# A change to a kernel

A Trainium2 kernel in raw Bass. Each change is traced through the code before it is run; then its result is given, and at the end why.

## The inputs

From the reference program:

~~~python
kernel_name = 'mk_xattn_seq_d4_seqx_r8_5ddc14'
~~~

The reference program's inputs, by name, type and shape:

~~~text
x: float32 [4, 256, 256]
ctx_2048: float32 [4, 256, 256]
mask_BxS2_bf1: bool [4, 256]
mask_BxS2_ik0: int32 [4, 256]
mask_Bx1xSxS2_ff0: float32 [4, 1, 256, 256]
L0_xattn_ln1_scale: float32 [256]
L0_xattn_ln1_offset: float32 [256]
L0_xattn_wq1: float32 [256, 2048]
L0_xattn_bq1: float32 [2048]
L0_xattn_wk1: float32 [256, 2048]
L0_xattn_bk1: float32 [2048]
L0_xattn_wv1: float32 [256, 2048]
L0_xattn_bv1: float32 [2048]
L0_xattn_wo1: float32 [2048, 256]
L0_xattn_bo1: float32 [256]
L0_xattn_bias_k1: float32 [1, 1, 16, 128]
L0_xattn_bias_v1: float32 [1, 1, 16, 128]
L0_xattn_ln2_scale: float32 [256]
L0_xattn_ln2_offset: float32 [256]
L0_xattn_wq2: float32 [256, 2048]
L0_xattn_bq2: float32 [2048]
L0_xattn_wk2: float32 [256, 2048]
L0_xattn_bk2: float32 [2048]
L0_xattn_wv2: float32 [256, 2048]
L0_xattn_bv2: float32 [2048]
L0_xattn_wo2: float32 [2048, 256]
L0_xattn_bo2: float32 [256]
L0_xattn_bias_k2: float32 [1, 1, 16, 128]
L0_xattn_bias_v2: float32 [1, 1, 16, 128]
L0_xattn_ln_mlp_scale: float32 [256]
L0_xattn_ln_mlp_offset: float32 [256]
L0_xattn_w_fc1: float32 [256, 1024]
L0_xattn_b_fc1: float32 [1024]
L0_xattn_w_fc2: float32 [1024, 256]
L0_xattn_b_fc2: float32 [256]
L1_xattn_ln1_w: float32 [256]
L1_xattn_ln1_b: float32 [256]
L1_xattn_q_w: float32 [256, 256]
L1_xattn_q_b: float32 [256]
L1_xattn_k_w: float32 [256, 256]
L1_xattn_k_b: float32 [256]
L1_xattn_v_w: float32 [256, 256]
L1_xattn_v_b: float32 [256]
L1_xattn_cproj_w: float32 [256, 256]
L1_xattn_cproj_b: float32 [256]
L1_xattn_ln2_w: float32 [256]
L1_xattn_ln2_b: float32 [256]
L1_xattn_fc_w: float32 [256, 1024]
L1_xattn_fc_b: float32 [1024]
L1_xattn_proj_w: float32 [1024, 256]
L1_xattn_proj_b: float32 [256]
L2_xattn_q_w: float32 [256, 256]
L2_xattn_q_b: float32 [256]
L2_xattn_kv_w: float32 [256, 512]
L2_xattn_kv_b: float32 [512]
L2_xattn_out_w: float32 [256, 256]
L2_xattn_out_b: float32 [256]
L2_xattn_postnorm_w: float32 [256]
L2_xattn_mlp_w1: float32 [256, 1024]
L2_xattn_mlp_b1: float32 [1024]
L2_xattn_mlp_w2: float32 [1024, 256]
L2_xattn_mlp_b2: float32 [256]
L3_xattn_Wq: float32 [256, 256]
L3_xattn_bq: float32 [256]
L3_xattn_Wk: float32 [256, 64]
L3_xattn_bk: float32 [64]
L3_xattn_Wv: float32 [256, 64]
L3_xattn_bv: float32 [64]
L3_xattn_Wo: float32 [256, 256]
L3_xattn_bo: float32 [256]
L3_xattn_gamma: float32 [256]
L3_xattn_beta: float32 [256]
~~~

## The kernel

This version passes the check below. Parts that the changes do not touch are left out, as marked.

~~~python
import math
from contextlib import ExitStack
import concourse.bass as bass
from concourse import mybir
F32 = mybir.dt.float32
F32R = mybir.dt.float32r
BF16 = mybir.dt.bfloat16
ALU = mybir.AluOpType
ACT = mybir.ActivationFunctionType
AX = mybir.AxisListType
NB = 4
TOK = 256
CH = 2048
# ... lines 14 to 25 left out
        self.engine, self.made = engine, {}
    def wait_ge(self, sem, value):
        if value > self.made.get(sem.name, 0):
            self.engine.wait_ge(sem, value)
            self.made[sem.name] = value
def f32(ap):
    return ap.bitcast(F32)
# ... lines 33 to 77 left out
def mm3(pe, o, wh, wl, xh, xl, first, last, skip=False):
    pe.matmul(o, wh, xh, start=first, stop=False, skip_group_check=skip)
    pe.matmul(o, wh, xl, start=False, stop=False, skip_group_check=skip)
    return pe.matmul(o, wl, xh, start=False, stop=last, skip_group_check=skip)
def ln_stats(dve, w, S, tag, k, src, scr, rms=False):
    st, mv, rs = scr["st"], scr["mv"], scr["rs"]
    dve.bn_stats(st[:, 0, :], src[:, 0, :])
    dve.bn_stats(st[:, 1, :], src[:, 1, :]).then_inc(S[tag + "_stats"])
    w.wait_ge(S[tag + "_stats"], k + 1)
    dve.bn_aggr(mv[:, 0, :], st[:, 0, :])
    dve.bn_aggr(mv[:, 1, :], st[:, 1, :]).then_inc(S[tag + "_moments"])
    if rms:
        w.wait_ge(S[tag + "_moments"], k + 1)
        dve.tensor_tensor(rs[:, 0:2], mv[:, :, 0], mv[:, :, 0], ALU.mult).then_inc(S[tag + "_square"])
        w.wait_ge(S[tag + "_square"], k - 19)
        dve.tensor_tensor(mv[:, :, 1], mv[:, :, 1], rs[:, 0:2], ALU.add).then_inc(S[tag + "_power"])
def ln_rsqrt(pool, w, S, tag, k, scr, eps, neghalf, rms=False):
    mv, rs = scr["mv"], scr["rs"]
# ... lines 96 to 99 left out
    w.wait_ge(S["neghalf"], 1)
    pool.tensor_scalar(rs[:, 2:4], mv[:, :, 1], eps, None, ALU.add).then_inc(S[tag + "_eps"])
    w.wait_ge(S[tag + "_eps"], k + 1)
    pool.tensor_tensor(rs[:, 4:6], rs[:, 2:4], neghalf, ALU.pow).then_inc(S[tag + "_rsqrt"])
def ln_norm(dve, w, S, tag, k, src, scr, rms=False):
    mv, rs, xn = scr["mv"], scr["rs"], scr["xn"]
# ... lines 106 to 114 left out
    return {"st": sb("bnst" + n, [128, 2, 6]), "mv": sb("bnmv" + n, [128, 2, 2]),
            "rs": sb("bnrs" + n, [128, 6]), "xn": sb("xn" + n, [128, 2, 256])}
# ... lines 117 to 158 left out
        self.nc, self.dram = nc, dram
        self.S = Sems(nc, top)
        self.pe, self.act, self.dve, self.pool, self.sp = nc.tensor, nc.scalar, nc.vector, nc.gpsimd, nc.sync
        self.pe_w, self.act_w, self.dve_w = Waits(nc.tensor), Waits(nc.scalar), Waits(nc.vector)
        self.pool_w, self.sp_w = Waits(nc.gpsimd), Waits(nc.sync)
        self.memory = Memory(nc, top)
        self.W, self.slot = {}, {}
# ... lines 166 to 182 left out
def piece_sp(c, k):
    S, r, p = c.S, k % 4, PIECES[k]
    c.sp_w.wait_ge(S["dve_split"], k - 3)
# ... lines 186 to 189 left out
    c.sp.dma_start(c.stage[:, r, :], src).then_inc(S[f"ld_piece{r}"], 16)
def piece_parts(c, k):
# ... lines 192 to 196 left out
    _, chunk, slot, j = p
# ... lines 198 to 200 left out
def piece_act(c, k):
    S, w = c.S, c.act_w
# ... lines 203 to 205 left out
    if p[0] == "w" and 8 <= p[1] < 16:
        w.wait_ge(S["pe_w"], 48 + 2 * p[2] + 2)
        w.wait_ge(S["pe_cst"], 1)
    if p[0] == "w" and 16 <= p[1] < 22:
        w.wait_ge(S["pe_w"], 112 + 2 * p[2] + 2)
        w.wait_ge(S["pe_cst"], 2)
    if p[0] == "w" and p[1] == 24:
        w.wait_ge(S["h_c"], 8)
    if scale != 1.0:
        c.act.activation(hi, src, ACT.Identity, scale=scale).then_inc(S["act_split"])
    else:
        c.act.copy(hi, src).then_inc(S["act_split"])
def piece_dve(c, k):
    S, w = c.S, c.dve_w
    src, hi, lo, scale = piece_parts(c, k)
    w.wait_ge(S["act_split"], k + 1)
    if scale != 1.0:
        c.dve.scalar_tensor_tensor(out=lo, in0=src, scalar=scale, in1=f32(hi), op0=ALU.mult,
                                   op1=ALU.subtract).then_inc(S["dve_split"])
    else:
        c.dve.tensor_tensor(lo, src, f32(hi), ALU.subtract).then_inc(S["dve_split"])
class Mlp:
# ... lines 228 to 241 left out
    def scr(self, c, b):
# ... lines 243 to 252 left out
def mlp_turn(c, s, b):
    S, w = c.S, c.pe_w
# ... lines 255 to 258 left out
    turn4(c.pe, s.M[b], s.scr(c, b)["xn"], c.ident).then_inc(S["m_hT"])
def mlp_high(c, s, b):
    c.act_w.wait_ge(c.S["m_hf"], 4 * s.m + b + 1)
    c.act.copy(s.tokens(c, b)[0], s.scr(c, b)["xn"][:]).then_inc(c.S["m_hhi"])
def mlp_rsqrt(c, s, b):
    ln_rsqrt(c.pool, c.pool_w, c.S, "ln", s.ln + b, s.scr(c, b), 1e-6 if s.rms else 1e-5, c.neghalf, s.rms)
def mlp_ahead_dve(c, s, b, x):
    S, dve, w, m, scr = c.S, c.dve, c.dve_w, s.m, s.scr(c, b)
# ... lines 267 to 282 left out
    elif x == "parts":
        h, l = s.tokens(c, b)
        w.wait_ge(S["m_hhi"], 4 * m + b + 1)
        dve.tensor_tensor(l, scr["xn"][:], f32(h), ALU.subtract).then_inc(S["m_hlo"])
def mlp_sp(c, s, prev, nxt):
    sp, w, S = c.sp, c.sp_w, c.S
    before_end(c, w, prev)
    sp.dma_start(s.b2[:], c.dram["rows"][s.row]).then_inc(S["ld_b2"], 16)
# ... lines 291 to 298 left out
def mlp_pe(c, s, prev, nxt):
    S, pe, w, m = c.S, c.pe, c.pe_w, s.m
    ca, cb = 16 + {0: 0, 1: 3, 2: 6}[m], 16 + {0: 1, 1: 4, 2: 7}[m]
    def fc1(i):
        g, f = i // 8, i % 8
        W = c.W[s.wa]
        w.wait_ge(S["dve_split"], chunk_done(ca, 2 + f // 4))
        w.wait_ge(S["m_hlo"], 4 * m + 2 * g + 2)
        if i < 2:
# ... lines 308 to 310 left out
            else:
                w.wait_ge(S["t_mx"], prev.o["mx"] + prev.all("mx"))
# ... lines 313 to 319 left out
    def fc2(i):
        g, f = i // 8, i % 8
        W = c.W[s.wb]
        w.wait_ge(S["m_gl"], 16 * m + i + 1)
        w.wait_ge(S["dve_split"], chunk_done(cb, f // 2))
        if f == 0:
# ... lines 326 to 331 left out
            else:
                w.wait_ge(S["t_ex"], prev.o["ex"] + prev.all("ex"))
                if g == 1:
                    w.wait_ge(S["t_os"], prev.o["os"] + prev.all("os"))
                    w.wait_ge(S["h_y"], 4 * prev.l)
# ... lines 337 to 342 left out
    for i in range(17):
# ... lines 344 to 350 left out
        for b, x in NORMS.get(i, ()):
            if x == "turn":
                if b == 2 and m == 0:
                    w.wait_ge(S["dve_ot"], NI)
                elif b == 2:
                    w.wait_ge(S["t_rows"], prev.o["g"] + prev.all("g"))
# ... lines 357 to 360 left out
    S, act, w, m = c.S, c.act, c.act_w, s.m
    def gelu(i):
        f, I = i % 8, 16 * m + i
# ... lines 364 to 381 left out
    S, dve, w, m = c.S, c.dve, c.dve_w, s.m
    def gelu_parts(i):
        I = 16 * m + i
# ... lines 385 to 414 left out
    S, pool, w, m = c.S, c.pool, c.pool_w, s.m
# ... lines 416 to 436 left out
def before_end(c, w, prev):
    if prev is None:
        attn_end(c, w)
    else:
        w.wait_ge(c.S["t_pv"], prev.o["pv"] + prev.all("pv"))
        w.wait_ge(c.S["t_os"], prev.o["os"] + prev.all("os"))
def mlp_end(c, w, m):
    S = c.S
# ... lines 445 to 448 left out
    if m:
        w.wait_ge(S["h_y"], 4 * m)
        w.wait_ge(S["h_xb"], 4 * m)
# ... lines 452 to 466 left out
        self.OTh, self.OTl = sb("OTh", [128, 256], F32R), sb("OTl", [128, 256], F32R)
        self.nm, self.ls, self.rl = (sb(n, [128, 4, 2]) for n in ("nm", "ls", "rl"))
# ... lines 469 to 474 left out
        self.scr = c.scr
        self.accB, self.S0, self.S1, self.QKB, self.VB, self.PTB, self.OTB, self.MISC = c.B
def attn_sp(c, s):
    S, sp, w, dram = c.S, c.sp, c.sp_w, c.dram
# ... lines 479 to 482 left out
    sp.dma_start(c.ident[:], dram["ident"]).then_inc(S["ld_ident"], 16)
    sp.dma_start(c.cols[:], dram["cols"]).then_inc(S["ld_cols"], 16)
    for k in range(4):
        piece_sp(c, k)
    sp.dma_start(s.bo[:], dram["rows"][ROWS["bo0"]]).then_inc(S["ld_bo"], 16)
# ... lines 488 to 492 left out
    sp.dma_start(s.bo[:], dram["rows"][ROWS["bo1"]]).then_inc(S["ld_bo"], 16)
    for k in range(40, 92):
        piece_sp(c, k)
def attn_pe(c, s, nxt):
    S, pe, w = c.S, c.pe, c.pe_w
    def warm(n):
        for _ in range(n):
            pe.matmul(s.QKB[:, 0:256], c.units[:, 0:128], c.units[:], start=True, stop=True)
    def turn_x(n):
# ... lines 502 to 506 left out
        turn4(pe, s.MISC, s.scr["xn"], c.ident).then_inc(S["pe_hT"])
    def queries_keys(i):
        a, b, h = dec(i)
        ch, p, o = 8 * a + h // 2, h // 2, (h % 2) * 128
        n, W = 4 * a + b, c.W[h // 2]
# ... lines 512 to 525 left out
    def values(i):
        a, b, h = dec(i)
        p, t = h // 2, i % 2
        W = c.W[p]
# ... lines 530 to 543 left out
        for t, bank in enumerate((s.S0, s.S1)):
# ... lines 545 to 565 left out
    def project(i):
        a, b, h = dec(i)
        n, p = i // 16, h // 2
        W, o = c.W[p], 1536 + (h % 2) * 256
# ... lines 570 to 577 left out
        m.then_inc(S["pe_w"])
# ... lines 579 to 594 left out
    def value_biases(a):
# ... lines 596 to 599 left out
        for h in range(16):
            W, o = c.W[h // 2], 1536 + (h % 2) * 256
# ... lines 602 to 604 left out
    w.wait_ge(S["units"], 1)
# ... lines 606 to 637 left out
def attn_act(c, s, nxt):
    S, act, w = c.S, c.act, c.act_w
    def tokens_high(n):
        w.wait_ge(S["dve_hf"], n + 1)
        w.wait_ge(S["pe_qk"], 16 * (n - 1))
        act.copy(c.hTh[:, :, (n % 2) * 256:(n % 2) * 256 + 256], s.scr["xn"][:]).then_inc(S["act_hhi"])
# ... lines 644 to 656 left out
        for t, bank in enumerate((s.S0, s.S1)):
# ... lines 658 to 661 left out
    def values(i):
        w.wait_ge(S["pe_v"], i // 2 + 1)
        w.wait_ge(S["pe_o"], i - 3)
        act.copy(s.Vh[:, (i // 2) % 2], s.VB[:]).then_inc(S["act_v"])
    def probs(i):
        w.wait_ge(S["pe_pT"], i + 1)
        w.wait_ge(S["pe_o"], i)
        act.copy(s.PTh[:], s.PTB[:]).then_inc(S["act_pt"])
    def heads_out(i):
        w.wait_ge(S["pe_o"], i + 1)
        w.wait_ge(S["pe_w"], i)
        act.copy(s.OTh[:], s.OTB[:, 0:256]).then_inc(S["act_ot"])
    def turned_pb(n):
# ... lines 675 to 677 left out
        act.copy(s.pbT[0:32, :], s.MISC[0:32, 0:256]).then_inc(S["act_pbT"])
    def biases(a):
        w.wait_ge(S["pe_cst"], a + 1)
        w.wait_ge(S["pe_close"], 4 * a)
        act.copy(s.Cst[:], s.MISC[:, 0:256]).then_inc(S["act_cst"])
# ... lines 683 to 713 left out
def attn_dve(c, s, nxt):
    S, dve, w = c.S, c.dve, c.dve_w
# ... lines 716 to 727 left out
    def scaled(n):
        a = n // 4
        w.wait_ge(S["pe_hT"], n + 1)
        w.wait_ge(S["ld_cols"], 16)
        for d in range(2):
            m = dve.tensor_scalar(xn[:, d, :], s.MISC[:, d * 256:d * 256 + 256], c.col("ln_s", a, d),
                                  c.col("ln_o", a, d), ALU.mult, ALU.add)
        m.then_inc(S["dve_hf"])
    def tokens_low(n):
        w.wait_ge(S["act_hhi"], n + 1)
        x = slice((n % 2) * 256, (n % 2) * 256 + 256)
        dve.tensor_tensor(c.hTl[:, :, x], xn[:], f32(c.hTh[:, :, x]), ALU.subtract).then_inc(S["dve_hlo"])
# ... lines 740 to 743 left out
        for t, bank in enumerate((s.S0, s.S1)):
# ... lines 745 to 755 left out
    def values(i):
        j = (i // 2) % 2
        w.wait_ge(S["act_v"], i // 2 + 1)
        dve.tensor_tensor(s.Vl[:, j], s.VB[:].rearrange("p (a b) -> p a b", a=2), f32(s.Vh[:, j]),
                          ALU.subtract).then_inc(S["dve_v"])
    def sums(i):
# ... lines 762 to 764 left out
        dve.reciprocal(s.rl[:, r, :], s.ls[:, r, :]).then_inc(S["dve_rl"])
# ... lines 766 to 769 left out
    def heads_out(i):
        w.wait_ge(S["act_ot"], i + 1)
        dve.tensor_tensor(s.OTl[:], s.OTB[:, 0:256], f32(s.OTh[:]), ALU.subtract).then_inc(S["dve_ot"])
# ... lines 773 to 777 left out
    def value_biases(a):
# ... lines 779 to 789 left out
        dve.tensor_tensor(s.BVl[:], bvf, f32(s.BVh[:]), ALU.subtract).then_inc(S["dve_bv"])
# ... lines 791 to 805 left out
    for a in range(2):
        dve.tensor_scalar(s.bqs[:, a, :], c.col("bq", a, 0, 16), SC, None, ALU.mult).then_inc(S["dve_bqs"])
# ... lines 808 to 852 left out
    S, pool, w = c.S, c.pool, c.pool_w
# ... lines 854 to 899 left out
    S = c.S
# ... lines 901 to 911 left out
MEET = {1: (2, 2), 2: (2, 4), 3: (1, 1)}
KEPT = {1: 8, 2: 7, 3: 6}
TILE_COUNTS = {"s": (64, 128, 128), "mx": (64, 128, 256), "st": (64, 128, 128), "ex": (64, 128, 128),
               "pv": (16, 16, 32), "os": (16, 16, 32), "g": (16, 32, 32)}
IN_MLP = {1: {0: ["mask"], 4: ["maskrow"], 6: ["k0", "k1", "kh", "kl"], 7: ["v0", "v1", "va", "k_out", "mask_out"],
              8: ["stats"], 9: ["norm"], 10: ["turn", "scale"], 11: ["th", "tl"], 12: ["q0", "q1", "qh", "ql"],
              13: ["q_out"]},
          2: {0: ["mask"], 4: ["maskrow"], 6: ["k0", "k1", "kh", "kl"], 7: ["v0", "v1", "va", "k_out", "mask_out"],
              9: ["turn", "th", "tl"], 10: ["q0", "q1", "qh", "ql"], 11: ["q_out", "x0", "x1", "xh", "xl"],
              12: ["x_out", "v2", "v3", "vb"]},
          3: {3: ["mask"], 6: ["k0", "kh", "kl"], 7: ["v0", "v1", "va", "k_out"], 8: ["maskparts"],
              9: ["turn", "th", "tl"], 10: ["q0", "q1", "qh", "ql"], 11: ["q_out"]}}
IN_LAYER = {1: {0: ["mask", "k0", "stats"], 1: ["k1", "kh"], 2: ["kl", "norm"], 3: ["k_out", "maskrow"],
                4: ["turn", "scale", "mask_out"], 5: ["v0", "th"], 6: ["v1", "va", "tl"], 8: ["q0"], 9: ["q1", "qh"],
                10: ["ql"], 11: ["q_out"]},
            2: {0: ["mask", "turn", "th"], 1: ["tl", "maskrow"], 3: ["q0"], 4: ["q1", "qh"], 5: ["ql"], 7: ["k0"],
                8: ["k1", "kh"], 9: ["kl"], 11: ["x0"], 12: ["x1", "xh"], 13: ["xl"],
                16: ["mask_out", "q_out", "k_out", "x_out"], 22: ["v0"], 23: ["v1", "va"], 26: ["v2"],
                27: ["v3", "vb"]},
            3: {0: ["mask", "turn", "th", "tl"], 2: ["q0"], 3: ["q1", "qh", "ql"], 5: ["k0", "kh", "kl"],
                6: ["q_out", "k_out"], 8: ["v0", "v1", "va"], 10: ["maskparts"]}}
HELD = {1: ("kvtq", "ktvq"), 2: ("kvtqxw", "tqkxvw"), 3: ("kvtq", "tqkv")}
POSTS = {1: [["po0", "on0"], ["po1", "on1"], ["onT", "oth"], ["otl"], ["c0"], ["c1", "y"]],
# ... lines 935 to 940 stand in the diff
              2: {2: [(0, "stats")], 5: [(0, "norm")], 8: [(0, "turn"), (0, "scale")], 11: [(0, "parts")],
                  14: [(1, "stats")], 17: [(1, "norm")], 20: [(1, "turn"), (1, "scale")], 23: [(1, "parts")]}}
class Heads:
    def __init__(self, c, l, sl, n_x, Y):
        self.l, self.W, self.n_x, self.Y = l, c.W[sl], n_x, Y
        self.nh, self.d, self.nkv = nh, d, nkv = {1: (16, 16, 16), 2: (16, 16, 16), 3: (32, 8, 8)}[l]
        self.nkt = nkt = 4 if l == 2 else 2
        self.NK = 128 * nkt
        self.units = nkt // 2
        self.G, self.L = GROUP[l], LAG[l]
        self.NR, self.NV = RING[l]
        self.P, self.KP = nh // 2, nkv if l == 3 else nkv // 2
        self.N = NB * self.P
        self.WD = WIDTH[l]
        self.TB = 2 * self.P * self.units // self.WD
        self.T = NB * self.TB
        self.four = 4 * self.units // self.WD
        self.R = 3 * d + (0 if l == 3 else 1)
        self.rep, self.rp = nh // nkv, 2 if l == 3 else 1
        self.nm_t = 2 if l != 3 else 1
        self.ch = 16 + {1: 2, 2: 5, 3: 8}[l]
        self.o = {n: sum(k[:l - 1]) for n, k in TILE_COUNTS.items()}
        self.SB, self.STB, self.OB, self.MB, self.RB, self.PB = c.B[1:3], c.B[3:5], c.B[0], c.B[5], c.B[6], c.B[7]
        self.n_po = 2 * (nh // 16)
# ... lines 965 to 967 left out
    def take_batch(self, j):
        self.main = self.main if self.Q else self.c_tiles()
        sb = self.main
        if j < self.NR:
            self.Q[j] = sb("Q", [128, self.P, 256], F32R)
            self.K[j] = sb("K", [128, self.KP, self.NK], F32R)
        self.V[j] = sb("V", [128, self.nkt, self.nkv, 32])
    def take_first(self, c):
# ... lines 976 to 981 left out
        else:
            self.mask = c.dram[f"mask{self.l}"]
# ... lines 984 to 989 left out
    def take_rest(self, c):
# ... lines 991 to 994 left out
        self.PT = [sb("PT", [128, self.nkt, 256]) for _ in range(self.NPT)]
# ... lines 996 to 1003 left out
        self.OS = sb("OS", [128, 2, self.nh // 4, 256])
        self.On = sb("On", [128, 2, 256])
        self.rl = sb("rl", [128, 2, self.nh])
        self.OTh, self.OTl = sb("OTh", [128, 2, 256], F32R), sb("OTl", [128, 2, 256], F32R)
        if self.l == 3:
            self.gam, self.bet = sb("gam", [128, 256]), sb("bet", [128, 256])
            self.Yo = sb("Yo", [128, 2, 2, 256])
    def all(self, n):
        return TILE_COUNTS[n][self.l - 1]
    def during(self, i):
        return IN_MLP[self.l].get(i, ())
    def preps(self, n):
        b = n // self.TB + 1
        return (b, IN_LAYER[self.l].get(n % self.TB, ())) if 0 < b < NB else (0, ())
    def norms(self, n):
# ... lines 1019 to 1029 stand in the diff
        return range(self.WD * n, self.WD * n + self.WD) if 0 <= n < self.T else ()
    def pk(self, b):
# ... lines 1032 to 1037 stand in the diff
    def attends_at(self, n):
        off, parts = MEET[self.l]
        g, k = divmod(n - self.L - off + 1, self.four)
        m = self.nkt // parts
        return [(g - 1, m * k + e) for e in range(m)] if 0 < g <= self.N // 2 and k < parts else []
    def mx(self, i):
        return self.o["mx"] + i * (1 if self.l == 1 else 2)
def spread_done(c, w, l):
    S = c.S
# ... lines 1047 to 1060 left out
def ones_queries(c, s, j):
    if s.l != 3 and j < s.NR:
        c.act.copy(s.Q[j][:], c.units[:].unsqueeze(1).broadcast_to([128, s.P, 256]))
def ones_values(c, s, j):
    n = s.nkt * s.nkv * 32 // 256
    c.act.copy(s.V[j][:].rearrange("p a b c -> p (a b c)").rearrange("p (a b) -> p a b", b=256),
               c.units[:].unsqueeze(1).broadcast_to([128, n, 256])).then_inc(c.S["ones_qv"])
def prep_bank_free(s, w, S, b, x):
    l, k = s.l, s.pk(b)
    order = HELD[l][min(b, 1)]
    if x != order[0]:
        before = order[order.index(x) - 1]
    elif b:
        before, k, b = HELD[l][min(b - 1, 1)][-1], k - 1, b - 1
# ... lines 1075 to 1081 left out
    elif before == "v":
        w.wait_ge(S["v0"], k + 1)
# ... lines 1084 to 1089 left out
def heads_prep_sp(c, s, b, x):
    S, sp, w, dram, l = c.S, c.sp, c.sp_w, c.dram, s.l
    j, r, d = b % 2, b % s.NR, s.d
    def slot_free():
        w.wait_ge(S["ones_k"], ONES[l] + min(b, s.NR - 1) + 1)
        w.wait_ge(S["ones_qv"], ONES[l] + min(b, s.NR - 1) + 1)
        if b >= s.NR:
            w.wait_ge(S["t_st"], s.o["st"] + (b - s.NR + 1) * s.nh * s.units)
    def spread(P, rows, dst, n, sem):
        for y in range(2):
            at = slice(64 * y + n, 64 * y + n + 3 * d - 2, 3)
            src = P[64 * y:64 * y + 64] if rows == 128 else P[0:64, 0, :]
            sp.dma_start(f32(dst[at]), f32(src)).then_inc(S[sem], 16)
    if x == "mask" and l == 3:
        if b >= 2:
            w.wait_ge(S["t_mx"], s.mx((b - 1) * s.nh))
            w.wait_ge(S["mask_low"], b - 1)
        sp.dma_start(s.M3[:, j], dram["mask3"][b].rearrange("(t p) s -> p t s", p=128)).then_inc(S[f"ld_m3{j}"], 16)
        sp.dma_start(s.MT[:, j], dram["mask3t"][b].rearrange("(s p) t -> p s t", p=128)).then_inc(S[f"ld_mt{j}"], 16)
    elif x == "mask":
        if b >= 2:
            w.wait_ge(S["mask_row"], s.pk(b) - 1)
        sp.dma_start(s.mraw[:, j, :], s.mask[b]).then_inc(S[f"ld_mask{j}"], 16)
        if b == 0:
            sp.dma_start(s.vb[:], dram["rows"][ROWS[f"vb{l}"]]).then_inc(S["ld_vb"], 16)
            sp.dma_start(s.ob[:], dram["rows"][ROWS[f"ob{l}"]]).then_inc(S["ld_ob"], 16)
    if x == "mask" and l == 3 and b == 0:
        sp.dma_start(s.vb[:], dram["rows"][ROWS[f"vb{l}"]]).then_inc(S["ld_vb"], 16)
        sp.dma_start(s.ob[:], dram["rows"][ROWS[f"ob{l}"]]).then_inc(S["ld_ob"], 16)
    elif x == "mask_out":
        w.wait_ge(S["mask_row"], s.pk(b) + 1)
        slot_free()
        for y in range(2):
            at = 64 * y + 3 * d
            sp.dma_start(f32(s.K[r][at:at + 1]), f32(s.mrow[0:s.KP, j, :])).then_inc(S[f"dma_mask{j}"], 16)
    elif x == "q_out":
        slot_free()
        w.wait_ge(S["hq"], s.pk(b) + 1)
        spread(s.qh, 128, s.Q[r], 0, "dma_hq")
        spread(s.qh, 128, s.Q[r], 1, "dma_hq")
        w.wait_ge(S["lq"], s.pk(b) + 1)
        spread(s.ql, 128, s.Q[r], 2, "dma_lq")
    elif x == "k_out":
        slot_free()
        rows, K = 64 if l == 3 else 128, s.K[r][:, :, 0:256]
        w.wait_ge(S["hk"], s.pk(b) + 1)
        spread(s.kh, rows, K, 0, "dma_hk")
        spread(s.kh, rows, K, 2, "dma_hk")
        w.wait_ge(S["lk"], s.pk(b) + 1)
# ... lines 1139 to 1147 left out
def heads_prep_pe(c, s, b, x):
    S, pe, w, l, W, ps = c.S, c.pe, c.pe_w, s.l, s.W, s.PB
# ... lines 1150 to 1169 left out
    if x == "turn":
        prep_bank_free(s, w, S, b, "t")
        if l == 1:
            w.wait_ge(S["ln_xn"], 13 + b)
            turn4(pe, ps, c.scr["xn"], c.ident).then_inc(S["h_T"])
        else:
            w.wait_ge(S[s.n_x[0]], s.n_x[1] + b)
            turn4(pe, ps, c.X[:, 2 * b:2 * b + 2, :], c.ident).then_inc(S["h_T"])
    elif x in ("q0", "q1"):
        weights()
        prep_bank_free(s, w, S, b, "q")
        w.wait_ge(S["h_lo"], s.pk(b) + 1)
# ... lines 1182 to 1184 left out
    elif x in ("k0", "k1"):
# ... lines 1186 to 1188 left out
        if x == "k1" or l == 3:
            z.then_inc(S["pk"])
# ... lines 1191 to 1196 left out
    elif x in ("x0", "x1"):
        prep_bank_free(s, w, S, b, "x")
        w.wait_ge(S["h_lo"], s.pk(b) + 1)
# ... lines 1200 to 1202 left out
    elif x in ("v2", "v3"):
        prep_bank_free(s, w, S, b, "w")
        w.wait_ge(S["h_lo"], s.pk(b) + 1)
# ... lines 1206 to 1208 left out
def heads_prep_act(c, s, b, x):
    S, act, w, l = c.S, c.act, c.act_w, s.l
# ... lines 1211 to 1218 left out
    def tokens_free():
        if b == 0:
            w.wait_ge(S["m_f1"], 16 * (l - 1) + 8)
        else:
            w.wait_ge(S["pq"], s.pk(b))
# ... lines 1224 to 1226 left out
    if x == "th" and l == 1:
        w.wait_ge(S["h_hf"], b + 1)
        tokens_free()
        act.copy(hTh, c.scr["xn"][:]).then_inc(S["h_hi"])
    elif x == "th":
        w.wait_ge(S["h_T"], s.pk(b) + 1)
        tokens_free()
        act.copy(hTh, s.PB[:].rearrange("p (a b) -> p a b", a=2)).then_inc(S["h_hi"])
# ... lines 1235 to 1242 left out
def heads_prep_dve(c, s, b, x):
    S, dve, w, l, d, nh = c.S, c.dve, c.dve_w, s.l, s.d, s.nh
    j, Xb, hTh, hTl = b % 2, c.X[:, 2 * b:2 * b + 2, :], c.hTh[:, :, 0:256], c.hTl[:, :, 0:256]
    def low(name, idx, bias, H, L, rows, n):
        w.wait_ge(S["h" + name], idx + 1)
        w.wait_ge(S["dma_l" + name], 32 * idx)
        for m in range(n):
            z = dve.scalar_tensor_tensor(out=L[0:rows, m, :], in0=s.PB[0:rows, m * 256:m * 256 + 256], scalar=bias(m),
                                         in1=f32(H[0:rows, m, :]), op0=ALU.add, op1=ALU.subtract)
        z.then_inc(S["l" + name])
    def values(half):
# ... lines 1254 to 1256 left out
        if b >= s.NV:
            w.wait_ge(S["t_pv"], s.o["pv"] + (b - s.NV + 1) * (nh // 4))
# ... lines 1259 to 1263 left out
    if x == "maskparts":
        w.wait_ge(S[f"ld_mt{j}"], 16 * (b // 2 + 1))
        if b >= 2:
            w.wait_ge(S["t_st"], s.o["st"] + (b - 1) * nh)
# ... lines 1268 to 1270 left out
        dve.scalar_tensor_tensor(out=s.MTl[:, j, :], in0=raw, scalar=BIG, in1=f32(s.MTh[:, j, :]), op0=ALU.max,
                                 op1=ALU.subtract).then_inc(S["mask_low"])
# ... lines 1273 to 1283 left out
    elif x == "tl":
        w.wait_ge(S["h_hi"], s.pk(b) + 1)
        src = c.scr["xn"][:] if l == 1 else s.PB[:].rearrange("p (a b) -> p a b", a=2)
        dve.tensor_tensor(hTl, src, f32(hTh), ALU.subtract).then_inc(S["h_lo"])
    elif x == "ql":
        low("q", s.pk(b), lambda m: s.qbs[:, m:m + 1], s.qh, s.ql, 128, 2)
    elif x == "kl":
        rows = 64 if l == 3 else 128
        if b == 0:
            dve.tensor_scalar(s.qbs[:], c.col("qb", l, 0, 2), QSCALE[s.ch], None, ALU.mult).then_inc(S["qbs"])
        low("k", s.pk(b), lambda m: c.col("kb", l, m)[0:rows], s.kh, s.kl, rows, s.nm_t)
    elif x == "xl":
        low("x", b, lambda m: c.col("kb", l, m), s.xh, s.xl, 128, 2)
    elif x == "va":
        w.wait_ge(S["pe_v0"], s.pk(b) + 1)
# ... lines 1299 to 1302 left out
def heads_prep_pool(c, s, b, x):
    S, pool, w, l, j = c.S, c.pool, c.pool_w, s.l, b % 2
    if x == "maskrow":
# ... lines 1306 to 1311 left out
        pool.tensor_scalar(s.mrow[:, j, 0:256], s.mraw[:, j, :], 0.0, BIG, ALU.is_equal, ALU.mult
                           ).then_inc(S["mask_row"])
    elif x == "stats":
        ln_rsqrt(pool, w, S, "ln", 12 + b, c.scr, 1e-5, c.neghalf)
    elif x == "th":
        if l == 1:
            w.wait_ge(S["ln_xn"], 13 + b)
        else:
            w.wait_ge(S["h_T"], s.pk(b) + 1)
        w.wait_ge(S["ld_ob"], 16 * l)
        for t in range(2):
            z = pool.tensor_tensor(s.Y[:, 2 * b + t, :], c.X[:, 2 * b + t, :], s.ob[:], ALU.add)
        z.then_inc(S["h_xb"])
def heads_post_pe(c, s, b, x):
    S, pe, w, l, W = c.S, c.pe, c.pe_w, s.l, s.W
# ... lines 1327 to 1334 stand in the diff
        w.wait_ge(S["h_on"], s.po(b, q))
        for g in range(4):
            z = pe.transpose(s.MB[:, g * 128:g * 128 + 128], s.OS[:, j, 4 * u + g, t * 128:t * 128 + 128], c.ident[:])
        z.then_inc(S["h_po"])
    elif x == "onT":
        w.wait_ge(S["h_on"], s.po(b + 1, 0))
        turn4(pe, s.MB, s.On, c.ident).then_inc(S["h_onT"])
    elif x in ("c0", "c1"):
        t = int(x[1])
        w.wait_ge(S["h_otl"], s.pk(b) + 1)
        oo = 1536 if l != 3 else 512
        for e in range(2):
            o = oo + e * 256
            z = mm3(pe, s.MB[:, t * 256:t * 256 + 256], s.OTh[:, e, t * 128:t * 128 + 128],
                    s.OTl[:, e, t * 128:t * 128 + 128], W[:, o:o + 256], W[:, CH + o:CH + o + 256], e == 0, e == 1)
        if t == 1:
            z.then_inc(S["h_c"])
def heads_post_act(c, s, b, x):
    S, w = c.S, c.act_w
    if x == "oth":
        w.wait_ge(S["h_onT"], s.pk(b) + 1)
        w.wait_ge(S["h_c"], s.pk(b))
        c.act.copy(s.OTh[:], s.MB[:]).then_inc(S["h_oth"])
def heads_post_dve(c, s, b, x):
# ... lines 1359 to 1365 stand in the diff
        w.wait_ge(S["h_onT"], s.pk(b))
        dve.reciprocal(rl, v[:, :, d]).then_inc(S["h_rl"])
        w.wait_ge(S["h_rl"], s.po(b, q) + 1)
        dve.tensor_tensor(s.On[:, t, 16 * d * u:16 * d * u + 16 * d].rearrange("p (h d) -> p h d", d=d),
                          v[:, :, 0:d], rl.unsqueeze(2).broadcast_to([128, 16, d]), ALU.mult).then_inc(S["h_on"])
    elif x == "otl":
        w.wait_ge(S["h_oth"], s.pk(b) + 1)
        w.wait_ge(S["h_c"], s.pk(b))
        dve.tensor_tensor(s.OTl[:], s.MB[:].rearrange("p (a b) -> p a b", a=2), f32(s.OTh[:]), ALU.subtract
                          ).then_inc(S["h_otl"])
    elif x == "y":
        Yb = s.Y[:, 2 * b:2 * b + 2, :]
        w.wait_ge(S["h_c"], s.pk(b) + 1)
        w.wait_ge(S["h_xb"], s.pk(b) + 1)
        dve.tensor_tensor(Yb, s.MB[:].rearrange("p (a b) -> p a b", a=2), Yb, ALU.add).then_inc(S["h_y"])
    elif x == "fstats":
        w.wait_ge(S["h_y"], s.pk(b) + 1)
        w.wait_ge(S["f_mul"], b)
        ln_stats(dve, w, S, "ln", 24 + b, s.Y[:, 2 * b:2 * b + 2, :], c.scr)
    elif x == "fnorm":
        ln_norm(dve, w, S, "ln", 24 + b, s.Y[:, 2 * b:2 * b + 2, :], c.scr)
def heads_post_pool(c, s, b, x):
    S, pool, w = c.S, c.pool, c.pool_w
    if x == "fstats":
        ln_rsqrt(pool, w, S, "ln", 24 + b, c.scr, 1e-6, c.neghalf)
    elif x == "fnorm":
        xn, Yo = c.scr["xn"], s.Yo[:, b % 2]
        w.wait_ge(S["ln_xn"], 25 + b)
        w.wait_ge(S["ld_gam"], 16)
        w.wait_ge(S["ld_bet"], 16)
        w.wait_ge(S[f"st_out{b % 2}"], 16 * (b // 2))
        pool.tensor_tensor(Yo[:, 0, :], xn[:, 0, :], s.gam[:], ALU.mult)
        pool.tensor_tensor(Yo[:, 1, :], xn[:, 1, :], s.gam[:], ALU.mult).then_inc(S["f_mul"])
# ... lines 1399 to 1404 stand in the diff
    if l == 3:
        sp.dma_start(s.gam[:], dram["rows"][ROWS["gamma"]]).then_inc(S["ld_gam"], 16)
        sp.dma_start(s.bet[:], dram["rows"][ROWS["beta"]]).then_inc(S["ld_bet"], 16)
    for n in range(s.steps()):
        b, steps = s.preps(n)
        for x in steps:
            heads_prep_sp(c, s, b, x)
        b, steps = s.posts_at(n - 1)
        if "fnorm" in steps:
            w.wait_ge(S["f_out"], b + 1)
# ... lines 1415 to 1422 stand in the diff
    def ready(b):
        for x in "qk":
            w.wait_ge(S["dma_h" + x], 64 * (s.pk(b) + 1))
            w.wait_ge(S["dma_l" + x], 32 * (s.pk(b) + 1))
        if l == 2:
            w.wait_ge(S["dma_hx"], 64 * (b + 1))
            w.wait_ge(S["dma_lx"], 32 * (b + 1))
        if l != 3:
            w.wait_ge(S[f"dma_mask{b % 2}"], 32 * (2 * (l - 1) + b // 2 + 1))
    def by_query(n):
        p, u, y = s.unit(n)
        q, r = p % s.P, p // s.P % s.NR
        at = slice(64 * y, 64 * y + s.R)
        w.wait_ge(S["t_mx"], s.o["mx"] + (n - 1) * (2 if l == 3 else 1))
        if l == 2:
            pe.matmul(s.SB[y][:], s.Q[r][at, q, u * 128:u * 128 + 128], s.K[r][at, q, :], start=True, stop=True
                      ).then_inc(S["t_s"])
            return
        for e in range(2):
            z = pe.matmul(s.SB[y][:, 256 * e:256 * e + 256], s.Q[r][at, q, 128 * e:128 * e + 128],
                          s.K[r][at, q // s.rp, :], start=True, stop=True)
        z.then_inc(S["t_s"])
    def by_key(n, e):
        p, u, y = s.unit(n)
        q, r, g = p % s.P, p // s.P % s.NR, 2 * p // s.G
        at, o = slice(64 * y, 64 * y + s.R + 2), (2 * u + e) * 128
# ... lines 1449 to 1456 left out
    def add_mask(n):
        b, bank = n // (s.WD * s.TB), s.STB[n % 2]
        w.wait_ge(S["mask_low"], b + 1)
        w.wait_ge(S["ident_r"], 1)
        pe.matmul(bank[:], s.identR[:], s.MTh[:, b % 2, :], start=False, stop=False, skip_group_check=True)
        pe.matmul(bank[:], s.identR[:], s.MTl[:, b % 2, :], start=False, stop=True, skip_group_check=True
# ... lines 1463 to 1481 left out
    def attend(gi, k):
        b, g = gi // (nh // 4), gi % (nh // 4)
        i0 = 4 * gi
        w.wait_ge(S["v0"], s.pk(b) + 1)
        if l == 2:
            w.wait_ge(S["v1"], b + 1)
        w.wait_ge(S["t_ex"], s.o["ex"] + (i0 + 4) * s.units)
        w.wait_ge(S["t_os"], s.o["os"] + gi)
        if gi == 0:
            w.wait_ge(S["m_x"], 4 * (l - 1) + 3)
        for q in range(4):
            z = pe.matmul(s.OB[32 * q:32 * q + 32, 0:256], s.V[b % s.NV][:, k, (4 * g + q) // s.rep, :],
# ... lines 1494 to 1496 left out
    def turn_maxima(g):
        w.wait_ge(S["t_np"], s.o["g"] + g + 1)
        w.wait_ge(S["t_rows"], s.o["g"] + g)
        pe.transpose(s.RB[0:4 * s.G, 0:128], f32(s.np[:, g % 2]).rearrange("p y a q t -> p (y a q t)"), c.ident[:]
                     ).then_inc(S["t_rT"])
    def keep_busy(n):
        off, parts = MEET[l]
        g, k = divmod(n - s.L - off + 1, s.four)
        start, end = n < s.L, n >= s.T
        if n < 2 or n >= s.T + s.L or g > 0 and 0 < k <= parts or l == 3 and not start:
            return
        w.wait_ge(S["m_x"], 4 * l)
        w.wait_ge(S["t_os"], s.o["os"] + max(0, g if k else g - 1))
        for _ in range(4 if start or end else 2):
            pe.matmul(s.OB[:, 0:256], c.units[:, 0:128], c.units[:], start=True, stop=True)
    for n in range(s.steps()):
        keep_busy(n)
# ... lines 1514 to 1516 left out
        keys(n - s.L)
# ... lines 1518 to 1522 left out
        for x in steps:
            heads_post_pe(c, s, b, x)
        b, steps = s.preps(n)
        for x in steps:
            heads_prep_pe(c, s, b, x)
        for b, x in s.norms(n):
            if x == "turn":
# ... lines 1530 to 1535 stand in the diff
        p, u, y = s.unit(n)
        i = 2 * p + y
        w.wait_ge(S["t_st"], s.o["st"] + n + 1)
        w.wait_ge(S["t_pv"], s.o["pv"] + (i - s.NPT) // 4 + 1)
        act.activation(s.PT[i % s.NPT][:, 2 * u:2 * u + 2, :].rearrange("p a b -> p (a b)"), s.STB[y][:], ACT.Exp
                       ).then_inc(S["t_ex"])
    def attended(gi):
        b, g, j = gi // (s.nh // 4), gi % (s.nh // 4), gi // (s.nh // 4) % 2
        w.wait_ge(S["t_pv"], s.o["pv"] + gi + 1)
        if b >= 2:
            w.wait_ge(S["h_po"], s.po(b - 1, 0))
        act.copy(s.OS[:, j, g, :], s.OB[:, 0:256]).then_inc(S["t_os"])
    def maxima_rows(g):
# ... lines 1549 to 1551 left out
        act.copy(s.rows[0:4 * s.G, g % 2, :], s.RB[0:4 * s.G, 0:128]).then_inc(S["t_rows"])
    mlp_end(c, w, l - 1)
    if l == 3:
        w.wait_ge(S["ld_ident"], 16)
        act.copy(s.identR[:], c.ident[:]).then_inc(S["ident_r"])
    for n in range(s.steps()):
# ... lines 1558 to 1570 left out
                if l == 2:
                    w.wait_ge(S["px"], 4)
                    w.wait_ge(S["pe_v1"], 4)
                mlp_high(c, nxt, b)
        for k in s.in_step(n - s.L):
            exps(k)
        for g in s.turns_at(n):
            maxima_rows(g)
# ... lines 1579 to 1584 stand in the diff
        p, u, y = s.unit(n)
        i = 2 * p + y
        g, h = i // s.G, i % s.G
        nm = s.nm[:, g % 4, h, :]
        w.wait_ge(S["t_np"], s.o["g"] + g - 3)
        w.wait_ge(S["t_s"], s.o["s"] + n + 1)
        if l == 1:
            dve.tensor_reduce(nm, s.SB[y][:].rearrange("p (a b) -> p a b", a=2), AX.X, ALU.max, negate=True
                              ).then_inc(S["t_mx"])
        elif l == 2:
            dve.tensor_reduce(nm[:, u:u + 1], s.SB[y][:], AX.X, ALU.max, negate=True).then_inc(S["t_mx"])
        else:
            j = i // s.nh % 2
            w.wait_ge(S[f"ld_m3{j}"], 16 * (i // s.nh // 2 + 1))
            for e in range(2):
                w.wait_ge(S["t_mx"], s.o["mx"] + 2 * i + e - 3)
                dve.tensor_tensor_reduce(out=s.Em[:, (2 * i + e) % 4], in0=s.SB[y][:, e * 256:e * 256 + 256],
                                         in1=s.M3[:, j, e, :], scale=-1.0, scalar=3.4e38, op0=ALU.add,
                                         op1=ALU.min, accum_out=nm[:, e:e + 1]).then_inc(S["t_mx"])
    mlp_end(c, w, l - 1)
    for n in range(s.steps()):
        for k in s.in_step(n)[:s.WD - 1]:
            maxima(k)
        b, steps = s.preps(n - 1)
        for x in steps:
            heads_prep_dve(c, s, b, x)
        b, steps = s.posts_at(n - 1)
        for x in steps:
            heads_post_dve(c, s, b, x)
        for b, x in s.norms(n - 1):
# ... lines 1615 to 1620 stand in the diff
        n, nm, np = s.o["g"] + g + 1, s.nm[:, g % 4].rearrange("p (q y) t -> p y q t", y=2), s.np[:, g % 2]
        w.wait_ge(S["t_mx"], s.mx((g + 1) * s.G))
        w.wait_ge(S["t_rT"], n - 2)
        pool.tensor_copy(np[:, :, 0], nm).then_inc(S["t_nh"])
        w.wait_ge(S["t_nh"], n)
        pool.tensor_tensor(np[:, :, 1], nm, f32(np[:, :, 0]), ALU.subtract).then_inc(S["t_np"])
    def maxima_rows(g):
        b, pair, n = g * s.G // s.nh, g * s.G % s.nh // 2, s.G // 2
        w.wait_ge(S["t_rows"], s.o["g"] + g + 1)
# ... lines 1630 to 1635 left out
    for n in range(s.steps()):
# ... lines 1637 to 1640 left out
        if n == 6 and s.NR > 2:
            ones_keys(c, s, 2)
        b, steps = s.preps(n - 1)
        for x in steps:
            heads_prep_pool(c, s, b, x)
        b, steps = s.posts_at(n - 1)
        for x in steps:
            heads_post_pool(c, s, b, x)
# ... lines 1649 to 1654 stand in the diff
    with ExitStack() as top:
        c = Common(nc, top, dram)
        S, sb = c.S, c.tiles()
        c.X = sb("X", [128, NB * 2, 256])
        c.ident = sb("ident", [128, 128])
        c.cols = sb("cols", [128, NCOL])
        c.neghalf = sb("neghalf", [128, 2])[:]
        c.stage = sb("stage", [128, 4, 512])
        c.units = sb("units", [128, 256], BF16)
        c.hTh, c.hTl = sb("hTh", [128, 2, 512], F32R), sb("hTl", [128, 2, 512], F32R)
        c.scr = ln_scratch(sb, "")
        c.CTh, c.CTl = sb("CTh", [128, 2, NB * TOK], F32R), sb("CTl", [128, 2, NB * TOK], F32R)
        c.take_slots((5, 2, 3, 4, 0, 1, 6, 7))
        c.B = [top.enter_context(nc.psum_tensor(f"bank{i}", [128, 512], F32)) for i in range(8)]
        nc.vector.memset(c.neghalf, -0.5).then_inc(S["neghalf"])
        nc.vector.memset(c.units[:], 1.0).then_inc(S["units"])
        mlps = [Mlp(c, 0, ACT.Gelu, 0, 1, ROWS["b2_0"], c.X, False, ("dve_x", 5), {}),
                Mlp(c, 1, ACT.Gelu_apprx_tanh, 3, 4, ROWS["b2_1"], c.X, False, ("h_y", 1), {0: [92, 93], 1: [94, 95]})]
# ... lines 1673 to 1682 left out
        for l in (1, 2, 3):
            m = mlps[l - 1]
            if l == 2:
                c.give_part(2, (0, 1536, CH, CH + 1536))
                c.take_slots((6,))
                late = c.tiles()
                Y = late("Y", [128, 8, 256])
# ... lines 1690 to 1799 left out
~~~

## The check

Each version is built for the chip and then run in the instruction-level simulator with its race detector on. The run must end, and the outputs must be finite and agree with the reference within bounds. A version can fail by a data race, a semaphore race, a deadlock, NaN or inf, wrong values, a read of memory that it has not written, or a refusal by the build. The simulator fills memory that was never written with NaN and refuses most reads of bytes that still belong to an earlier tile.

## Change 1, to the kernel above

~~~diff
--- before.py
+++ after.py
@@ -935,6 +935,7 @@
          2: [["po0", "on0"], [], ["po1", "on1"], [], ["onT", "oth"], ["otl"], [], ["c0"], ["c1", "y"]],
          3: [["po0", "on0"], ["po1", "on1"], ["po2", "on2"], ["po3", "on3"], ["onT", "oth", "otl"], [],
              ["c0", "c1", "y"], ["fstats"], ["fnorm"]]}
+POSTS_LAST = {9: ["po0", "on0"], 10: ["po1", "on1"]}
 POSTS_MLP = [["po0", "on0"], ["po1", "on1"], ["onT", "oth", "otl"], ["c0", "c1", "y"]]
 NEXT_NORMS = {1: {0: [(0, "stats")], 2: [(0, "norm")], 4: [(0, "turn"), (0, "scale")], 6: [(0, "parts")],
                   8: [(1, "stats")], 10: [(1, "norm")], 12: [(1, "turn"), (1, "scale")], 14: [(1, "parts")]},
@@ -1019,11 +1020,13 @@
         return NEXT_NORMS[self.l].get(n - 3 * self.TB, ()) if self.l < 3 else ()
     def posts_at(self, n):
         b, k = divmod(n - self.L - sum(MEET[self.l]) + 1, self.TB)
-        return (b - 1, POSTS[self.l][k]) if 0 < b < (NB + 1 if self.l == 3 else 4) and k < len(POSTS[self.l]) else (0, ())
+        if self.l == 3 and b == 3 and k in POSTS_LAST:
+            return 3, POSTS_LAST[k]
+        return (b - 1, POSTS[self.l][k]) if 0 < b < NB and k < len(POSTS[self.l]) else (0, ())
     def post_at(self, i):
         return POSTS_MLP[i] if i < len(POSTS_MLP) else ()
     def steps(self):
-        return self.T + self.L + sum(MEET[self.l]) + (len(POSTS[3]) if self.l == 3 else 0)
+        return self.T + self.L + sum(MEET[self.l])
     def unit(self, n):
         return n // 2 // self.units, n // 2 % self.units, n % 2
     def in_step(self, n):
@@ -1032,6 +1035,10 @@
         return 4 * (self.l - 1) + b
     def po(self, b, q):
         return {1: 0, 2: 8, 3: 16}[self.l] + b * self.n_po + q
+    def po_at(self, b, q):
+        if self.l == 3 and b == 3:
+            return q % 2, q // 2
+        return q // (self.nh // 16), q % (self.nh // 16)
     def turns_at(self, n):
         g, r = divmod(n - TURN[self.l] + 1, self.G * self.units // self.WD)
         return [g - 1] if r == 0 and 0 < g <= 2 * self.N // self.G else []
@@ -1327,8 +1334,8 @@
     nh, j = s.nh, b % 2
     if x[:2] == "po":
         q = int(x[2:])
-        t, u = q // (nh // 16), q % (nh // 16)
-        w.wait_ge(S["t_os"], s.o["os"] + (b + 1) * (nh // 4))
+        t, u = s.po_at(b, q)
+        w.wait_ge(S["t_os"], s.o["os"] + (b + 1) * (nh // 4) - (4 if l == 3 and b == 3 and u == 0 else 0))
         if q == 0:
             w.wait_ge(S["h_y"], s.pk(b))
             w.wait_ge(S["m_x"], 4 * l)
@@ -1359,7 +1366,7 @@
     S, dve, w, d, nh = c.S, c.dve, c.dve_w, s.d, s.nh
     if x[:2] == "on" and x != "onT":
         q = int(x[2:])
-        t, u = q // (nh // 16), q % (nh // 16)
+        t, u = s.po_at(b, q)
         v = s.MB[:].rearrange("p (h c) -> p h c", c=32)
         rl = s.rl[:, t, 16 * u:16 * u + 16]
         w.wait_ge(S["h_po"], s.po(b, q) + 1)
@@ -1399,6 +1406,104 @@
         w.wait_ge(S["f_mul"], b + 1)
         pool.tensor_tensor(Yo[:, 0, :], Yo[:, 0, :], s.bet[:], ALU.add)
         pool.tensor_tensor(Yo[:, 1, :], Yo[:, 1, :], s.bet[:], ALU.add).then_inc(S["f_out"])
+def close_pe(c, s):
+    S, pe, w, W, P = c.S, c.pe, c.pe_w, s.W, s.pk(3)
+    def keep_busy(n):
+        for _ in range(n):
+            pe.matmul(s.OB[:, 0:256], c.units[:, 0:128], c.units[:], start=True, stop=True)
+    w.wait_ge(S["t_os"], s.o["os"] + s.all("os"))
+    w.wait_ge(S["t_rows"], s.o["g"] + s.all("g"))
+    w.wait_ge(S["h_on"], s.po(3, 2))
+    for t, bank in enumerate((s.MB, s.RB)):
+        for g in range(4):
+            z = pe.transpose(bank[:, g * 128:g * 128 + 128], s.OS[:, 1, 4 + g, t * 128:t * 128 + 128], c.ident[:])
+        z.then_inc(S["h_po"])
+    keep_busy(4)
+    w.wait_ge(S["v0"], P + 1)
+    for t in range(2):
+        w.wait_ge(S["h_on"], s.po(3, 3 + t))
+        for d in range(2):
+            z = pe.transpose((s.PB, s.RB)[t][:, d * 128:d * 128 + 128], s.On[:, t, d * 128:d * 128 + 128], c.ident[:])
+        z.then_inc(S["h_onT"])
+    keep_busy(8)
+    w.wait_ge(S["t_mx"], s.o["mx"] + s.all("mx"))
+    for t in range(2):
+        w.wait_ge(S["h_otl"], P + 1 + t)
+        for e in range(2):
+            o, k = 512 + e * 256, slice(t * 128, t * 128 + 128)
+            z = mm3(pe, s.SB[t][:, 0:256], s.OTh[:, e, k], s.OTl[:, e, k], W[:, o:o + 256], W[:, CH + o:CH + o + 256],
+                    e == 0, e == 1)
+        z.then_inc(S["h_c"])
+def close_act(c, s):
+    S, w, P = c.S, c.act_w, s.pk(3)
+    w.wait_ge(S["h_c"], P)
+    for t in range(2):
+        k = slice(t * 128, t * 128 + 128)
+        w.wait_ge(S["h_onT"], P + 1 + t)
+        c.act.copy(s.OTh[:, :, k], (s.PB, s.RB)[t][:, 0:256].rearrange("p (a b) -> p a b", a=2)).then_inc(S["h_oth"])
+def close_dve(c, s):
+    S, dve, w, d, P = c.S, c.dve, c.dve_w, s.d, s.pk(3)
+    scr = c.scr
+    st, mv, rs = scr["st"], scr["mv"], scr["rs"]
+    def divided(t):
+        v = (s.MB, s.RB)[t][:].rearrange("p (h c) -> p h c", c=32)
+        rl = s.rl[:, t, 16:32]
+        w.wait_ge(S["h_po"], s.po(3, 2 + t) + 1)
+        dve.reciprocal(rl, v[:, :, d]).then_inc(S["h_rl"])
+        w.wait_ge(S["h_rl"], s.po(3, 2 + t) + 1)
+        dve.tensor_tensor(s.On[:, t, 16 * d:32 * d].rearrange("p (h d) -> p h d", d=d), v[:, :, 0:d],
+                          rl.unsqueeze(2).broadcast_to([128, 16, d]), ALU.mult).then_inc(S["h_on"])
+    def low(t):
+        k = slice(t * 128, t * 128 + 128)
+        w.wait_ge(S["h_oth"], P + 1 + t)
+        dve.tensor_tensor(s.OTl[:, :, k], (s.PB, s.RB)[t][:, 0:256].rearrange("p (a b) -> p a b", a=2),
+                          f32(s.OTh[:, :, k]), ALU.subtract).then_inc(S["h_otl"])
+    def moments(t):
+        X = s.Y[:, 6 + t, :]
+        w.wait_ge(S["h_c"], P + 1 + t)
+        w.wait_ge(S["h_xb"], P + 1)
+        dve.tensor_tensor(X, s.SB[t][:, 0:256], X, ALU.add).then_inc(S["h_y"])
+        w.wait_ge(S["h_y"], P + 1 + t)
+        dve.bn_stats(st[:, t, :], X).then_inc(S["ln_stats"])
+        w.wait_ge(S["ln_stats"], 28 + t)
+        dve.bn_aggr(mv[:, t, :], st[:, t, :]).then_inc(S["ln_moments"])
+        w.wait_ge(S["ln_moments"], 28 + t)
+    def centred(t):
+        w.wait_ge(S["ld_gam"], 16)
+        w.wait_ge(S["st_out1"], 16)
+        dve.scalar_tensor_tensor(out=s.Yo[:, 1, t, :], in0=s.Y[:, 6 + t, :], scalar=mv[:, t, 0:1], in1=s.gam[:],
+                                 op0=ALU.subtract, op1=ALU.mult).then_inc(S["f_centred"])
+    def scaled(t):
+        w.wait_ge(S["f_centred"], t + 1)
+        w.wait_ge(S["ln_rsqrt"], 28 + t)
+        w.wait_ge(S["ld_bet"], 16)
+        dve.scalar_tensor_tensor(out=s.Yo[:, 1, t, :], in0=s.Yo[:, 1, t, :], scalar=rs[:, 4 + t:5 + t], in1=s.bet[:],
+                                 op0=ALU.mult, op1=ALU.add).then_inc(S["f_out"])
+    w.wait_ge(S["h_onT"], P)
+    for t in range(2):
+        divided(t)
+    w.wait_ge(S["h_c"], P)
+    for t in range(2):
+        low(t)
+    moments(0)
+    centred(0)
+    moments(1)
+    scaled(0)
+    centred(1)
+    scaled(1)
+def close_pool(c, s):
+    S, pool, w = c.S, c.pool, c.pool_w
+    mv, rs = c.scr["mv"], c.scr["rs"]
+    for t in range(2):
+        w.wait_ge(S["ln_moments"], 28 + t)
+        pool.tensor_scalar(rs[:, 2 + t:3 + t], mv[:, t, 1:2], 1e-6, None, ALU.add).then_inc(S["ln_eps"])
+        w.wait_ge(S["ln_eps"], 28 + t)
+        pool.tensor_tensor(rs[:, 4 + t:5 + t], rs[:, 2 + t:3 + t], c.neghalf[:, 0:1], ALU.pow).then_inc(S["ln_rsqrt"])
+def close_sp(c, s):
+    S, sp, w = c.S, c.sp, c.sp_w
+    for t in range(2):
+        w.wait_ge(S["f_out"], 4 + t)
+        sp.dma_start(c.dram["out"][3][128 * t:128 * t + 128], s.Yo[:, 1, t, :]).then_inc(S["st_out1"], 16)
 def heads_sp(c, s):
     S, sp, w, dram, l = c.S, c.sp, c.sp_w, c.dram, s.l
     mlp_end(c, w, l - 1)
@@ -1415,8 +1520,9 @@
             sp.dma_start(dram["out"][b].rearrange("(t p) d -> p t d", p=128), s.Yo[:, b % 2]
                          ).then_inc(S[f"st_out{b % 2}"], 16)
     if l == 3:
+        close_sp(c, s)
         w.wait_ge(S["st_out0"], 32)
-        w.wait_ge(S["st_out1"], 32)
+        w.wait_ge(S["st_out1"], 48)
 def heads_pe(c, s, nxt):
     S, pe, w, l = c.S, c.pe, c.pe_w, s.l
     nh, nkt = s.nh, s.nkt
@@ -1530,6 +1636,8 @@
                 if b == 0:
                     w.wait_ge(S["lq"] if l == 1 else S["v1"], 4)
                 mlp_turn(c, nxt, b)
+    if l == 3:
+        close_pe(c, s)
 def heads_act(c, s, nxt):
     S, act, w, l = c.S, c.act, c.act_w, s.l
     def exps(n):
@@ -1579,6 +1687,8 @@
         for gi, k in s.attends_at(n):
             if k == s.nkt - 1:
                 attended(gi)
+    if l == 3:
+        close_act(c, s)
 def heads_dve(c, s, nxt):
     S, dve, w, l = c.S, c.dve, c.dve_w, s.l
     def maxima(n):
@@ -1615,6 +1725,8 @@
             mlp_ahead_dve(c, nxt, b, x)
         for k in s.in_step(n)[s.WD - 1:]:
             maxima(k)
+    if l == 3:
+        close_dve(c, s)
 def heads_pool(c, s, nxt):
     S, pool, w, l = c.S, c.pool, c.pool_w, s.l
     def maxima_parts(g):
@@ -1649,6 +1761,8 @@
         for b, x in s.norms(n - 1):
             if x == "stats":
                 mlp_rsqrt(c, nxt, b)
+    if l == 3:
+        close_pool(c, s)
 def program(nc, x_in, ctx_in, mask1, mask2, mask3, mask3t, wts, cols_in, rows_in, ident_in, out):
     dram = {"x": x_in, "ctx": ctx_in, "mask1": mask1, "mask2": mask2, "mask3": mask3, "mask3t": mask3t, "wts": wts,
             "cols": cols_in, "rows": rows_in, "ident": ident_in, "out": out}
~~~

### Trace

1. Hunks in order.
- `POSTS_LAST`: `po0/on0` at k=9, `po1/on1` at k=10.
- `posts_at`, `steps`: layer 3 loses 9 trailing steps, and batch 3 leaves the `POSTS[3]` schedule.
- `po_at`: for batch 3, (t,u) = (q%2, q//2).
- `heads_post_pe`: `t_os` wait lowered by 4 for u=0; `OS`, `MB`.
- `heads_post_dve`: same (t,u); `rl`, `On`.
- `close_*`: banks `MB`, `RB`, `PB`, `OB`, `SB[0..1]`; `On`, `OTh`, `OTl`, `Y`, `Yo`, `st`, `mv`, `rs`; new semaphore `f_centred`.
- `heads_sp`: `st_out1` 32 → 48.

2. Constants for l=3: nh=32, d=8, units=1, P=16, N=64, n_po=4, `pk(3)`=11, `po(3,q)`=28+q. Offsets: os 32, g 48, mx 192. `WIDTH` is left out. Layers 1 and 2 use step keys 11 and 27 with TB=16/WD and 32/WD, so WD=1 there. The `[:s.WD - 1]` split then serves only layer 3, which points to WD=2, TB=16, T=64, four=2. `POSTS[3]` uses k=0..8, so keys 9 and 10 are free and below 16.

3. Do the shorter `steps` still cover all the work? n runs to L+65. `attends_at`: `divmod(n-L, 2)` puts group gi at n=L+2(gi+1), so gi=31 lands at L+64. Batch 2's posts sit at n−L−1=48..56; `fnorm` comes at L+58 on the `posts_at(n - 1)` engines. `on1` of batch 3 comes at L+60. All fit.

4. Can the early `po0` of batch 3 block or read unwritten `OS`?
- It reads `OS[:, 1, 0..3]`, which are groups 24..27, and waits `t_os` ≥ 32+32−4 = 60, meaning 28 groups.
- `attended(27)` is at step L+56, and `po0` is at index L+58. The producer is earlier.
- `MB` reuse: `h_y` ≥ 11 is batch 2's `y` (k=6), the last reader. `h_on` ≥ 28 holds after batch 2's `on3`.
- `po1` waits `h_on` ≥ 29, which is `on0` finishing its read of `MB`.
- `on0` waits `h_onT` ≥ 11, so batch 2's turn has read `On`.
- `on0`/`on1` fill `On[:, 0/1, 0:128]` and `rl[:, t, 0:16]`. `h_po`, `h_rl` and `h_on` each reach 30.

5. `f_mul` and `ln_xn` guarded `xn`, which the new code does not touch.

6. First part of `close_pe`.
- `t_os` ≥ 64: `OS[:, 1, 4..7]` is written, and ACT is finished with `OB`, so `keep_busy` may overwrite it.
- `t_rows` ≥ 80: the last ACT read of `RB` is done.
- `h_on` ≥ 30: `MB` is free.
- `h_po` becomes 31 (`MB`), then 32 (`RB`). `divided(t)` waits `po(3,2+t)+1` = 31, 32, and the same numbers on `h_rl`.
- DVE reads `MB` while PE writes `RB` or `OB`: banks 5, 6 and 0.
- `On[:, t, 128:256]` completes both rows. `v[:, :, 8]` is the sum column, as in the `on` step.

7. Second transposes: is each target bank free?
- t=0 writes `PB` after `v0` ≥ 12. `HELD[3][1]` = "tqkv" ends in v, and `prep_bank_free` releases "v" on `v0` ≥ k+1, so this is the last user. The wait `h_on` ≥ 31 covers `On[:, 0]`.
- t=1 writes `RB` after `h_on` ≥ 32, the increment on the multiply that last reads `RB`.
- `h_onT` goes to 12, 13.
- Layout: columns `d*128` hold feature chunk d over 128 tokens. The view `(a b), a=2` matches `OTh[:, :, k]`, which `mm3` reads as `OTh[:, e, k]`.

8. Do ACT and DVE collide on `PB` or `RB`? The Trainium skill, "PSUM — Partial Sum Buffer", counts read against read on one bank as a collision. `low(t)` waits `h_oth` ≥ 12+t, the ACT copy of that same bank. ACT on `RB` may overlap only DVE on `PB`. Both engines wait `h_c` ≥ 11 before overwriting `OTh`/`OTl`, which batch 2's `mm3` read.

9. Projection. `t_mx` ≥ 448 frees both `SB` banks. `h_otl` 12, 13 gates each t, and `h_otl` follows `h_oth`. Each group opens with `start` (e==0) in its own bank, with `o` = 512, 768 equal to `oo + e*256`. `h_c` goes to 12, 13. `moments(0)` reads bank 1 while PE writes bank 2.

10. Norm counts.
- `fstats` for k=24..26 leaves `ln_stats` at 27. `ln_eps` and `ln_rsqrt` are at 27 by their `k + 1` waits, and `ln_moments` is incremented once per call. The new waits 28, 29 match one increment per t.
- `Y[:, 6+t]` was written by Pool (`h_xb` ≥ 12). `h_y` 12, 13 orders the add before `bn_stats`.
- `ln_moments` orders `bn_aggr` before the pointer scalar `mv[:, t, 0:1]` and before Pool's read.
- Concurrent accesses are on disjoint bytes: Pool reads `mv[:, 0, 1]` while DVE writes `mv[:, 1]`, and Pool writes `rs[:, 3]`, `rs[:, 5]` while DVE reads `rs[:, 4]`.
- Batch 2's `ln_norm` is left out. It precedes `on0` on DVE, and many waited increments lie between it and the new `mv` writes.
- Arithmetic: (x−mean)·γ·rstd+β with eps 1e-6, the same product as before.

11. `f_out` now has two incrementing engines. Can SP's wait for 3 be met by DVE? `scaled(0)` waits `ln_rsqrt` ≥ 28. That Pool instruction is issued after batch 2's `f_out` add. The Trainium skill, "GPSIMD Engine Reference", has each core serve instructions in turn and completion need all eight. Increment 3 therefore precedes 4. SP's waits 4 and 5 name `scaled(0)` and `scaled(1)` uniquely.

12. `st_out1`. `centred(0)` waits 16, which is batch 1's store out of `Yo[:, 1]`. The two new DMAs are issued only after `f_out` ≥ 4, so they cannot feed that wait. They are in flight together, but the only later wait is the full 48. `st_out0` stays 32 (batches 0, 2). The t=0 store reads `Yo[:, 1, 0]` while DVE writes `Yo[:, 1, 1]`. Output rows 0:128 and 128:256 are both written.

13. Legality. Each DVE op has at most one PSUM tensor input, Pool touches only SBUF, and the transposes write fp32. No tile is added. `Sems` is left out, so the allocation of `f_centred` cannot be counted; lines 1690–1799 are also left out.

14. Weighing. No printed line gives a fault, certain or possible. The riskiest new accesses are the second write of `RB`, closed by `w.wait_ge(S["h_on"], s.po(3, 3 + t))`, and the shared `f_out`, closed by `w.wait_ge(S["ln_rsqrt"], 28 + t)`. The remaining doubt is WD=2, which is inferred, and the omitted lines. The version is expected to pass.

Verdict before the run: it passes the check (chance of passing: 82 in 100).

### Result

The version passed the check. It also gave the right result on a Trainium2 chip.

## Why change 1 passed

A near version failed with a data race:

~~~text
PsumBankConflict: PSUM bank conflict (core 0): PE WRITE(bank7) and the earlier Activation READ(bank7) both use PSUM bank 7, partitions 0-31, and nothing orders them: the earlier instruction is Activation instruction #1561 and engine PE is only synchronized with Activation instructions through #1560.
Prior Instruction I-20866 : ACT TensorCopy wait:S[s_h_onT]>=12 out=[dt.float32r@OTh_162_18563_set:[[512, 128], [256, 2], [1, 128]]] in=[dt.float32@bank7_set:[[512, 128], [256, 2], [1, 128]]]  update:S[s_h_oth]++1
[cut]
~~~

From that version to this one:

~~~diff
--- before.py
+++ after.py
@@ -1424,6 +1424,5 @@
         w.wait_ge(S["h_on"], s.po(3, 3 + t))
         for d in range(2):
-            z = pe.transpose(s.PB[:, d * 256 + t * 128:d * 256 + t * 128 + 128], s.On[:, t, d * 128:d * 128 + 128],
-                             c.ident[:])
+            z = pe.transpose((s.PB, s.RB)[t][:, d * 128:d * 128 + 128], s.On[:, t, d * 128:d * 128 + 128], c.ident[:])
         z.then_inc(S["h_onT"])
     keep_busy(8)
@@ -1442,5 +1441,5 @@
         k = slice(t * 128, t * 128 + 128)
         w.wait_ge(S["h_onT"], P + 1 + t)
-        c.act.copy(s.OTh[:, :, k], s.PB[:].rearrange("p (a b) -> p a b", a=2)[:, :, k]).then_inc(S["h_oth"])
+        c.act.copy(s.OTh[:, :, k], (s.PB, s.RB)[t][:, 0:256].rearrange("p (a b) -> p a b", a=2)).then_inc(S["h_oth"])
 def close_dve(c, s):
     S, dve, w, d, P = c.S, c.dve, c.dve_w, s.d, s.pk(3)
@@ -1458,6 +1457,6 @@
         k = slice(t * 128, t * 128 + 128)
         w.wait_ge(S["h_oth"], P + 1 + t)
-        dve.tensor_tensor(s.OTl[:, :, k], s.PB[:].rearrange("p (a b) -> p a b", a=2)[:, :, k], f32(s.OTh[:, :, k]),
-                          ALU.subtract).then_inc(S["h_otl"])
+        dve.tensor_tensor(s.OTl[:, :, k], (s.PB, s.RB)[t][:, 0:256].rearrange("p (a b) -> p a b", a=2),
+                          f32(s.OTh[:, :, k]), ALU.subtract).then_inc(S["h_otl"])
     def moments(t):
         X = s.Y[:, 6 + t, :]
~~~

The riskiest place is the second set of transposes in `close_pe`, which run in two halves (t=0, t=1) while ACT and DVE already read the first half.

In the near version both halves went into `s.PB`, which is `c.B[7]`, at columns `d * 256 + t * 128`. ACT's t=0 copy waits `h_c` ≥ 11 and then `h_onT` ≥ 12, as the message prints: `wait:S[s_h_onT]>=12`, input `bank7`. PE's t=1 transposes wait only `h_on` ≥ `s.po(3, 4)` = 32, a DVE increment that says nothing about ACT. The message names a PE write to bank 7; its line is cut, but in the printed code the t=1 transposes are the only PE writes to that bank after `h_onT` reaches 12, since the later matmuls go to `OB` and `SB`.

The columns were disjoint, which does not help. The rule comes from the Trainium skill, "PSUM — Partial Sum Buffer": two engines on one bank and quadrant collide even at different addresses. The message agrees.

This version writes `(s.PB, s.RB)[t]`, so t=1 lands in bank 6 while ACT reads bank 7. `RB` is free then: `w.wait_ge(S["h_on"], s.po(3, 3 + t))` at t=1 is the increment on the multiply in `divided(1)`, the last read of `RB`. DVE's `low(t)` waits `h_oth` ≥ 12+t, so ACT and DVE never share a bank.

The trace in hindsight. Steps 7 and 8 decided it: each half has its own bank, `RB` is released by `h_on` ≥ 32, and `low(t)` follows ACT's copy. The trace never named the PE-write against ACT-read pair that the two banks separate. Steps 2 to 4 rested on the inferred WD=2, step 7 on the left-out increment of `v0`, step 10 on the left-out `ln_norm` and `ln_rsqrt` lines, step 13 on the left-out `Sems`. The pass settles that the step counts cover all work, that `f_centred` is allocated, and that the detector accepts the shared `f_out`.

To carry over. When a PSUM stage is split into halves so that a reader starts on the first half while PE writes the second, check that the halves sit in different banks (or quadrants), since disjoint columns of one bank still collide. Also check that the borrowed bank's last reader is waited for.
